# Filler matmuls on the tensor engine to hold the PE clock through the tail of attention, routing, and the starts of the expert and combine phases

A Trainium2 kernel in raw Bass, reviewed for correctness before it was run.

## The reference

~~~python
import numpy as np
import jax
import jax.numpy as jnp
def _softmax(x, axis=-1):
    return jax.nn.softmax(x, axis=axis)
def _gelu(x):
    return jax.nn.gelu(x, approximate=True)
def _silu(x):
    return jax.nn.silu(x)
def _sigmoid(x):
    return jax.nn.sigmoid(x)
def _layernorm(x, axis=-1, eps=1e-05):
    m = jnp.mean(x, axis=axis, keepdims=True)
    v = jnp.var(x, axis=axis, keepdims=True)
    return (x - m) / jnp.sqrt(v + eps)
def _scatter_add(tgt, idx, src, axis=0):
    return tgt.at[idx].add(src)
def _segment_sum(src, seg, n):
    return jax.ops.segment_sum(src, seg, n)
kernel_name = 'mk_seq_postln_d1_jaxref_r4_78abd4'
def setup_inputs(seed: int=0):
    np.random.seed(seed)
    _w = jnp.asarray
    def _L0_attn_setup():
        import jax, jax.numpy as jnp
        import numpy as np
        N_HEAD = 16
        LATENT = 32
        def _rotate_half(x):
            xe = x[..., ::2]
            xo = x[..., 1::2]
            return jnp.stack((-xo, xe), axis=-1).reshape(x.shape)
        def _rope_tables(T, latent_dim, dtype):
            inv_freq = 1.0 / 10000.0 ** (jnp.arange(0, latent_dim, 2, dtype=jnp.float32) / latent_dim)
            t = jnp.arange(T, dtype=jnp.float32)
            freqs = jnp.outer(t, inv_freq)
            cos = jnp.repeat(jnp.cos(freqs), 2, axis=-1)[:, :latent_dim]
            sin = jnp.repeat(jnp.sin(freqs), 2, axis=-1)[:, :latent_dim]
            return (cos.astype(dtype), sin.astype(dtype))
        key = jax.random.key(seed)
        ks = jax.random.split(key, 14)
        C = 256
        hd = C // N_HEAD
        L = LATENT
        s = 0.02
        return {'x': jax.random.normal(ks[0], (4, 512, C), jnp.float32), 'c_attn_w': jax.random.normal(ks[1], (3 * C, C), jnp.float32) * s, 'c_attn_b': jnp.zeros((3 * C,), jnp.float32), 'q2l_w': jax.random.normal(ks[2], (L, hd), jnp.float32) * s, 'q2l_b': jnp.zeros((L,), jnp.float32), 'kv2l_w': jax.random.normal(ks[3], (L, hd), jnp.float32) * s, 'kv2l_b': jnp.zeros((L,), jnp.float32), 'l2o_w': jax.random.normal(ks[4], (hd, L), jnp.float32) * s, 'l2o_b': jnp.zeros((hd,), jnp.float32), 'wqk_w': jax.random.normal(ks[5], (L, L), jnp.float32) * s, 'wqk_b': jnp.zeros((L,), jnp.float32), 'cproj_w': jax.random.normal(ks[6], (C, C), jnp.float32) * s, 'cproj_b': jnp.zeros((C,), jnp.float32)}
    _L0_attn_in = _L0_attn_setup()
    def _L0_ffn_setup():
        import jax, jax.numpy as jnp
        import numpy as np
        DIM = 256
        E = 8
        K = 2
        EPS = 1e-05
        def _ln(x, g, b):
            mu = jnp.mean(x, axis=-1, keepdims=True)
            var = jnp.mean(jnp.square(x - mu), axis=-1, keepdims=True)
            return (x - mu) * jax.lax.rsqrt(var + EPS) * g + b
        key = jax.random.key(seed)
        ks = jax.random.split(key, 8)
        H = 2 * DIM
        s_in = 1.0 / np.sqrt(DIM)
        s_h = 1.0 / np.sqrt(H)
        return {'x': jax.random.normal(ks[0], (2, 512, DIM), dtype=jnp.float32), 'gate_w': jax.random.uniform(ks[1], (DIM, E), minval=-s_in, maxval=s_in, dtype=jnp.float32), 'w1': jax.random.uniform(ks[2], (E, DIM, H), minval=-s_in, maxval=s_in, dtype=jnp.float32), 'b1': jax.random.uniform(ks[3], (E, H), minval=-s_in, maxval=s_in, dtype=jnp.float32), 'ln1_g': jnp.ones((E, H), dtype=jnp.float32), 'ln1_b': jnp.zeros((E, H), dtype=jnp.float32), 'w2': jax.random.uniform(ks[4], (E, H, DIM), minval=-s_h, maxval=s_h, dtype=jnp.float32), 'b2': jax.random.uniform(ks[5], (E, DIM), minval=-s_h, maxval=s_h, dtype=jnp.float32), 'ln_g': jnp.ones((DIM,), dtype=jnp.float32), 'ln_b': jnp.zeros((DIM,), dtype=jnp.float32)}
    _L0_ffn_in = _L0_ffn_setup()
    _d = {'L0_attn_x': _L0_attn_in['x'], 'L0_attn_c_attn_w': _L0_attn_in['c_attn_w'], 'L0_attn_c_attn_b': _L0_attn_in['c_attn_b'], 'L0_attn_q2l_w': _L0_attn_in['q2l_w'], 'L0_attn_q2l_b': _L0_attn_in['q2l_b'], 'L0_attn_kv2l_w': _L0_attn_in['kv2l_w'], 'L0_attn_kv2l_b': _L0_attn_in['kv2l_b'], 'L0_attn_l2o_w': _L0_attn_in['l2o_w'], 'L0_attn_l2o_b': _L0_attn_in['l2o_b'], 'L0_attn_wqk_w': _L0_attn_in['wqk_w'], 'L0_attn_wqk_b': _L0_attn_in['wqk_b'], 'L0_attn_cproj_w': _L0_attn_in['cproj_w'], 'L0_attn_cproj_b': _L0_attn_in['cproj_b'], 'L0_ffn_gate_w': _L0_ffn_in['gate_w'], 'L0_ffn_w1': _L0_ffn_in['w1'], 'L0_ffn_b1': _L0_ffn_in['b1'], 'L0_ffn_ln1_g': _L0_ffn_in['ln1_g'], 'L0_ffn_ln1_b': _L0_ffn_in['ln1_b'], 'L0_ffn_w2': _L0_ffn_in['w2'], 'L0_ffn_b2': _L0_ffn_in['b2'], 'L0_ffn_ln_g': _L0_ffn_in['ln_g'], 'L0_ffn_ln_b': _L0_ffn_in['ln_b']}
    _x0 = _d['L0_attn_x']
    _d['L0_attn_x'] = jax.random.normal(jax.random.fold_in(jax.random.key(seed), 1), (8, 1024, 256), dtype=_x0.dtype)
    del _x0
    return _d
def reference(L0_attn_x, L0_attn_c_attn_w, L0_attn_c_attn_b, L0_attn_q2l_w, L0_attn_q2l_b, L0_attn_kv2l_w, L0_attn_kv2l_b, L0_attn_l2o_w, L0_attn_l2o_b, L0_attn_wqk_w, L0_attn_wqk_b, L0_attn_cproj_w, L0_attn_cproj_b, L0_ffn_gate_w, L0_ffn_w1, L0_ffn_b1, L0_ffn_ln1_g, L0_ffn_ln1_b, L0_ffn_w2, L0_ffn_b2, L0_ffn_ln_g, L0_ffn_ln_b):
    def _L0_attn_ref(x, c_attn_w, c_attn_b, q2l_w, q2l_b, kv2l_w, kv2l_b, l2o_w, l2o_b, wqk_w, wqk_b, cproj_w, cproj_b):
        import jax, jax.numpy as jnp
        import numpy as np
        N_HEAD = 16
        LATENT = 32
        def _rotate_half(x):
            xe = x[..., ::2]
            xo = x[..., 1::2]
            return jnp.stack((-xo, xe), axis=-1).reshape(x.shape)
        def _rope_tables(T, latent_dim, dtype):
            inv_freq = 1.0 / 10000.0 ** (jnp.arange(0, latent_dim, 2, dtype=jnp.float32) / latent_dim)
            t = jnp.arange(T, dtype=jnp.float32)
            freqs = jnp.outer(t, inv_freq)
            cos = jnp.repeat(jnp.cos(freqs), 2, axis=-1)[:, :latent_dim]
            sin = jnp.repeat(jnp.sin(freqs), 2, axis=-1)[:, :latent_dim]
            return (cos.astype(dtype), sin.astype(dtype))
        B, T, C = x.shape
        H = N_HEAD
        hd = C // H
        L = q2l_w.shape[0]
        qkv = x @ c_attn_w.T + c_attn_b
        q, k, v = jnp.split(qkv, 3, axis=2)
        def heads(t):
            return t.reshape(B, T, H, hd).transpose(0, 2, 1, 3)
        q, k, v = (heads(q), heads(k), heads(v))
        q_lat = q @ q2l_w.T + q2l_b
        k_lat = k @ kv2l_w.T + kv2l_b
        v_lat = v @ kv2l_w.T + kv2l_b
        cos, sin = _rope_tables(T, L, x.dtype)
        cos = cos[None, None]
        sin = sin[None, None]
        q_lat = q_lat * cos + _rotate_half(q_lat) * sin
        k_lat = k_lat * cos + _rotate_half(k_lat) * sin
        q_for_k = q_lat @ wqk_w.T + wqk_b
        att = jnp.einsum('bhql,bhkl->bhqk', q_for_k, k_lat) * L ** (-0.5)
        causal = jnp.tril(jnp.ones((T, T), dtype=bool))
        att = jnp.where(causal[None, None], att, -jnp.inf)
        att = jax.nn.softmax(att, axis=-1)
        y_lat = jnp.einsum('bhqk,bhkl->bhql', att, v_lat)
        y = y_lat @ l2o_w.T + l2o_b
        y = y.transpose(0, 2, 1, 3).reshape(B, T, C)
        return y @ cproj_w.T + cproj_b
    def _L0_ffn_ref(x, gate_w, w1, b1, ln1_g, ln1_b, w2, b2, ln_g, ln_b):
        import jax, jax.numpy as jnp
        import numpy as np
        DIM = 256
        E = 8
        K = 2
        EPS = 1e-05
        def _ln(x, g, b):
            mu = jnp.mean(x, axis=-1, keepdims=True)
            var = jnp.mean(jnp.square(x - mu), axis=-1, keepdims=True)
            return (x - mu) * jax.lax.rsqrt(var + EPS) * g + b
        shape = x.shape
        xf = x.reshape(-1, shape[-1])
        gates = jax.nn.softmax(xf @ gate_w, axis=-1)
        topw, topi = jax.lax.top_k(gates, K)
        topw = topw / jnp.sum(topw, axis=-1, keepdims=True)
        combine = jnp.sum(topw[:, :, None] * jax.nn.one_hot(topi, E, dtype=xf.dtype), axis=1)
        h = jnp.einsum('td,edh->teh', xf, w1) + b1
        h = _ln(h, ln1_g, ln1_b)
        h = jax.nn.gelu(h, approximate=False)
        y = jnp.einsum('teh,ehd->ted', h, w2) + b2
        out = jnp.einsum('ted,te->td', y, combine)
        out = _ln(out + xf, ln_g, ln_b)
        return out.reshape(shape)
    x = L0_attn_x
    x = _layernorm(x + _L0_attn_ref(x, L0_attn_c_attn_w, L0_attn_c_attn_b, L0_attn_q2l_w, L0_attn_q2l_b, L0_attn_kv2l_w, L0_attn_kv2l_b, L0_attn_l2o_w, L0_attn_l2o_b, L0_attn_wqk_w, L0_attn_wqk_b, L0_attn_cproj_w, L0_attn_cproj_b), axis=-1)
    x = _layernorm(x + _L0_ffn_ref(x, L0_ffn_gate_w, L0_ffn_w1, L0_ffn_b1, L0_ffn_ln1_g, L0_ffn_ln1_b, L0_ffn_w2, L0_ffn_b2, L0_ffn_ln_g, L0_ffn_ln_b), axis=-1)
    return x
_drawn_inputs = setup_inputs
def setup_inputs(seed=0):
    import zlib
    import numpy as np
    out = dict(_drawn_inputs(seed))
    spreads = {'L0_attn_c_attn_b': (0.0, 0.8),
     'L0_attn_q2l_b': (0.0, 0.8),
     'L0_attn_kv2l_b': (0.0, 0.8),
     'L0_attn_l2o_b': (0.0, 0.1),
     'L0_attn_wqk_b': (0.0, 0.8),
     'L0_attn_cproj_b': (0.0, 0.1),
     'L0_ffn_ln1_g': (1.0, 0.2),
     'L0_ffn_ln1_b': (0.0, 0.569),
     'L0_ffn_ln_g': (1.0, 0.2),
     'L0_ffn_ln_b': (0.0, 0.1)}
    factors = {'L0_attn_c_attn_w': 8.0,
     'L0_attn_q2l_w': 8.0,
     'L0_attn_kv2l_w': 8.0,
     'L0_attn_l2o_w': 7.786,
     'L0_attn_wqk_w': 8.0,
     'L0_ffn_b1': 6.037,
     'L0_ffn_b2': 5.949}
    for name, (base, spread) in spreads.items():
        noise = np.random.default_rng([zlib.crc32(name.encode()), seed]).standard_normal(out[name].shape)
        drawn = base * np.exp(spread * noise) if base else spread * noise
        out[name] = jnp.asarray(drawn.astype(out[name].dtype))
    for name, factor in factors.items():
        out[name] = (out[name] * factor).astype(out[name].dtype)
    return out
~~~

## The kernel before

This version passed the check below.

Parts that the change does not touch are left out, as marked.

~~~python
from contextlib import ExitStack
import numpy as np
import concourse.bass as bass
from concourse import mybir
F32, F32R, BF16 = mybir.dt.float32, mybir.dt.float32r, mybir.dt.bfloat16
I32, U32 = mybir.dt.int32, mybir.dt.uint32
ACT = mybir.ActivationFunctionType
ALU = mybir.AluOpType
AX_X = mybir.AxisListType.X
P = 128
B, T, C = 8, 1024, 256
NH, HD, L = 16, 16, 32
HG = P // L
GROUPS = NH // HG
KC = C // P
TB = T // P
HALF = 512
E, H = 8, 512
FC = H // P
TILES = B * TB
MAX_TILES = 2 * TILES + E
HALF_TILES = MAX_TILES // 2
CAP = B * T + P
ROWS = E * CAP + E * P
CG = 4
BF16_BITS = ("mask", "before", "ones")
EPS = 1e-5
NEG = -1e30
STEPS = [(0, (0, 1)), (0, (2, 3)), (1, (0, 1)), (1, (2, 3)), (1, (4, 5)), (1, (6, 7))]
DIAG_STEPS = (0, 1, 4, 5)
UNITS = GROUPS * B
VW = HD + 1
def weight_phase(nc, dram, wts, consts, lat_dram, token_of_row, xs):
    with ExitStack() as ctx:
        sb = lambda name, shape, dt=F32: ctx.enter_context(nc.sbuf_tensor(name, shape, dt))
        sem = lambda name: ctx.enter_context(nc.semaphore(name))
        wn = sb("wn", [P, 6, C])
        bd_lat = sb("bd_lat", [P, 2, 2 * P])
        kv_bd = sb("kv_bd", [P, 2, P])
        lo_bd = sb("lo_bd", [P, 2, P])
        b_cols = sb("b_cols", [P, 6])
        lat_b = sb("lat_b", [P, 2])
        bv_rep = sb("bv_rep", [P, 2, P])
        kvb_rep = sb("kvb_rep", [P, 2, P])
        lo_b = sb("lo_b", [P, 1])
        wqk_raw = sb("wqk_raw", [P, P])
        qb_raw = sb("qb_raw", [P, 1])
        cproj_b = sb("cproj_b", [P, C])
# ... lines 49 to 52 left out
        lat_ps = [ctx.enter_context(nc.psum_tensor(f"lat_ps{i}", [P, HALF], F32)) for i in range(4)]
        vo_ps = [ctx.enter_context(nc.psum_tensor(f"vo_ps{i}", [P, HALF], F32)) for i in range(2)]
        m_ps = ctx.enter_context(nc.psum_tensor("m_ps", [P, HALF], F32))
        b_ps = ctx.enter_context(nc.psum_tensor("b_ps", [P, HALF], F32))
# ... lines 57 to 60 left out
        vo_b_ready, lat_kept = sem("vo_b_ready"), sem("lat_kept")
        block = ctx.enter_context(nc.Block())
        loads = [(wn, "w_nat"), (bd_lat, "bd_lat"), (kv_bd, "kv_bd"), (lo_bd, "lo_bd"), (b_cols, "b_cols"),
                 (lat_b, "lat_b"), (bv_rep, "bv_rep"), (kvb_rep, "kvb_rep"), (lo_b, "lo_b"),
                 (wqk_raw, "wqk_bd"), (qb_raw, "wqk_b"), (wts["cproj"], "cproj"), (cproj_b, "cproj_b")]
        tables = [(wts["gate"], "gate"), (consts["cos"], "cos"), (consts["sin"], "sin"),
                  (consts["ident"], "ident"), (consts["mask"], "mask")]
        @block.sync
        def _(sp):
# ... lines 70 to 162 left out
PLACES = {
# ... lines 164 to 170 left out
def attention_phase(nc, dram, wts, consts, xs, lat_dram, inv_dram, x1_dram, token_of_row, routes, tail, attention,
                    ffn):
    with ExitStack() as ctx:
        sb = lambda name, shape, dt=F32: attention.enter_context(nc.sbuf_tensor(name, shape, dt))
        sem = lambda name: ctx.enter_context(nc.semaphore(name))
# ... lines 176 to 196 left out
        ring = [ctx.enter_context(nc.psum_tensor(f"ring{i}", [P, HALF], F32)) for i in range(4)]
        sc = [attention.enter_context(nc.psum_tensor(f"scores_T{i}", [P, HALF], F32)) for i in range(3)]
        o_ps = attention.enter_context(nc.psum_tensor("o_ps", [P, HALF], F32))
# ... lines 200 to 231 left out
        def unit_items(n):
# ... lines 233 to 256 left out
            if n % 2:
                put("Y", ("Y", n))
            if g == 0 and b:
                put("X", *[("X", b, kc) for kc in range(KC)])
            if g == 0:
# ... lines 262 to 265 left out
            if g == GROUPS - 1:
# ... lines 267 to 269 left out
                ahead = 1 if b == B - 1 else 0
                at += [(first - ahead + pace * tb, ("ZT", b, tb)) for tb in range(TB)]
                put("NORM", ("NORM", b))
                put("STORE", ("STORE", b))
# ... lines 274 to 276 left out
            if n == 0:
                at.append((-25, ("TABLES", 0)))
            return [(24 * n + place, it) for place, it in at]
        def is_late(it):
            return (it[0] == "Y" and it[1] == UNITS - 1
                    or it[0] in ("C", "NORM", "NX", "ZT", "G", "STORE", "R", "CNT", "SCAT") and it[1] == B - 1)
        R_STEPS, R_CHOSEN, R_COUNTED = 22, 12, 15
        items = [it for _, it in sorted((p for n in range(UNITS) for p in unit_items(n)), key=lambda p: p[0])]
        main, late = [it for it in items if not is_late(it)], [it for it in items if is_late(it)]
        items = main + late
        RING = ("S", "U", "WQ", "MT", "C", "ZT", "G", "V", "CNT")
        ring_place = {it: i for i, it in enumerate(it for it in items if it[0] in RING)}
        def freed(it):
            kind = it[0]
            if kind == "S":
                return max_taken, 48 * it[1] + s_place[it[2:]] + 1
            if kind == "U":
                return u_ready[it[2]], 2 * it[1] + it[3] + 1
            if kind == "WQ":
                return q_lo_ready, 2 * it[1] + it[2] + 1
            if kind == "MT":
                return max_lo_ready, it[1] + 1
            if kind == "V":
                return v_ready, TB // 2 * it[1] + it[2] + 1
            if kind == "CNT":
                return routed, R_STEPS * it[1] + R_COUNTED
            signal = {"C": z_ready, "ZT": z_T_ready, "G": logits_ready}[kind]
            return signal, TB * it[1] + it[2] + 1
        ring_users = sorted(ring_place, key=lambda it: ring_place[it])
        def sync_items(sp, items):
            for it in items:
                kind, n = it[:2]
                if kind == "TABLES":
                    for dst, name in ((rank, "rank"), (base, "base"), (before, "before"), (ones, "ones"),
                                      (ids_f, "ids_f")):
                        sp.dma_start(dst[:], dram[name]).then_inc(tables, 16)
                elif kind == "LAT":
                    if n:
                        sp.wait_ge(u_ready[1], 2 * n)
                    sp.dma_start(lat_w[:].bitcast(F32), lat_dram[n % GROUPS]).then_inc(lat_loaded, 16)
                elif kind == "X":
                    kc = it[2]
                    if 2 * n + kc > KC:
                        sp.wait_ge(x_lo_ready, 2 * n + kc - KC)
                    sp.dma_start(x_raw[:], dram["xT"][n, P * kc:P * kc + P, :]).then_inc(x_loaded, 16)
# ... lines 322 to 326 left out
                elif kind == "STACK":
                    side, part = it[2:]
                    cols = slice(HALF * part, HALF * part + HALF)
                    sp.wait_ge((q_lo_ready, k_lo_ready)[side], 2 * n + part + 1)
                    held = n - (3 if side == 0 and part == 1 else 2)
                    if held >= 0:
                        sp.wait_ge(sc_full, 48 * held + ((16, 48), (32, 48))[side][part])
# ... lines 334 to 343 left out
                elif kind == "PACK":
                    sp.wait_ge(o_moved, 2 * n + 2)
                    if n % 4 == 0 and n >= 4:
                        sp.wait_ge(z_ready, TB * (n // GROUPS))
                    sp.dma_start(sums[:], o_sb[HD:P:32, :]).then_inc(sums_loaded, 16)
# ... lines 349 to 352 left out
                elif kind == "INV":
# ... lines 354 to 359 left out
                    sp.dma_start(inv_rep[row:row + P // 2, :],
                                 inv_dram[n].unsqueeze(1).to_broadcast([HG, HD, T])).then_inc(inv_spread, 16)
                elif kind == "RES":
                    if n:
# ... lines 364 to 369 left out
        def tensor_items(pe, items):
            for it in items:
# ... lines 372 to 377 left out
                if kind == "B":
# ... lines 379 to 385 left out
                    for j, (kb, q0, w, cols) in enumerate(blocks):
                        if t + j >= 3:
                            pe.wait_ge(exp_done, t + j - 2)
                        nc.tensor.matmul(sc[(t + j) % 3][:, HALF - w:HALF], k_stack[:, n % 2, h, P * kb:P * kb + P],
                                         q_stack[c][:, row_buf(n, c), h, q0 - HALF * c:q0 - HALF * c + w],
                                         start=True, stop=True).then_inc(sc_full, 1)
                elif kind == "PV":
                    s, j = it[2:]
# ... lines 394 to 400 left out
                    if s == 0 and g == 0 and j == 0:
                        pe.wait_ge(v_ready, TB // 2 * (b + 1))
                    if s in (0, 2) and j == 0 and 2 * n + c:
                        pe.wait_ge(o_moved, 2 * n + c)
                    for h in range(HG):
# ... lines 406 to 409 left out
                elif kind == "V":
                    if it[2] == 0 and n:
                        pe.wait_ge(x_lo_ready, KC * n)
                    for j in range(2):
# ... lines 414 to 420 left out
                elif kind == "U":
                    side, part = it[2:]
                    if side == 0 and part == 0:
                        if n >= GROUPS:
                            pe.wait_ge(x_lo_ready, KC * (n // GROUPS))
# ... lines 426 to 432 left out
                elif kind == "WQ":
                    part = it[2]
                    pe.wait_ge(rope_done[0], 2 * n + part + 1)
                    nc.tensor.matmul(out[:], wts["wqk"][:], u[0][:, HALF * part:HALF * part + HALF],
                                     start=True, stop=True).then_inc(ring_full, 1)
                elif kind == "S":
                    h, qb, part = it[2:]
                    if (h, qb, part) == row_parts[0]:
                        pe.wait_ge(stacked[0][0], 48 * n + 48)
                        pe.wait_ge(stacked[1][0], 48 * n + 48)
                    if (h, qb, part) == (0, 4, 0):
                        pe.wait_ge(stacked[0][1], 48 * n + 48)
                    if (h, qb, part) == (0, 4, 1):
                        pe.wait_ge(stacked[1][1], 48 * n + 48)
                    k0, k1 = HALF * part, min(HALF * part + HALF, P * (qb + 1))
                    nc.tensor.matmul(out[:, 0:k1 - k0], q_stack[qb // 4][0:3 * L, row_buf(n, qb // 4), h, P * (qb % 4):P * (qb % 4) + P],
                                     k_stack[0:3 * L, n % 2, h, k0:k1], start=True, stop=True).then_inc(ring_full, 1)
                elif kind == "MT":
                    pe.wait_ge(max_taken, 48 * n + 48)
                    nc.tensor.transpose(out[0:HG * TB, 0:P], neg_max[:, n % 2, :],
                                        consts["ident"][:]).then_inc(ring_full, 1)
                elif kind == "C":
                    tb = it[2]
                    if tb == 0:
                        pe.wait_ge(y_ready, 2 * n + 2)
                    for i in range(2):
                        last = nc.tensor.matmul(out[:, 0:C], y_T[:, i, P * tb:P * tb + P], wts["cproj"][:, i, :],
                                                start=i == 0, stop=i == 1)
                    last.then_inc(ring_full, 1)
                elif kind == "ZT":
                    tb = it[2]
                    pe.wait_ge(x1_ready, TB * n + tb + 1)
                    for kc in range(KC):
                        last = nc.tensor.transpose(out[:, P * kc:P * kc + P], z[:, tb, P * kc:P * kc + P],
                                                   consts["ident"][:])
                    last.then_inc(ring_full, 1)
                elif kind == "G":
                    tb = it[2]
                    pe.wait_ge(z_T_ready, TB * n + tb + 1)
                    for kc in range(KC):
                        last = nc.tensor.matmul(out[:, 0:E], z_T_of(n, tb)[:, P * kc:P * kc + P],
                                                wts["gate"][:, kc, :], start=kc == 0, stop=kc == KC - 1)
                    last.then_inc(ring_full, 1)
                elif kind == "CNT":
                    if n == 0:
                        pe.wait_ge(tables, 80)
                    pe.wait_ge(routed, R_STEPS * n + R_CHOSEN)
                    nc.tensor.matmul(out[:, 0:E * (TB + 1)], before[:], flat(chosen[:]), start=True, stop=False)
                    for tb in range(TB):
                        dst = out[:, E * (tb + 1):E * (TB + 1)].rearrange("p (t e) -> p t e", e=E)
                        last = nc.tensor.matmul(dst, ones[:], chosen[:, tb:tb + 1, :].to_broadcast([P, TB - tb, E]),
                                                start=False, stop=tb == TB - 1)
                    last.then_inc(ring_full, 1)
        def scalar_items(act, items):
            for it in items:
                kind, n = it[:2]
                if kind in RING:
                    place = ring_place[it]
                    src = ring[place % 4]
                if kind == "B":
                    s, h = it[2:]
                    t = 2 * (24 * n + HG * s + h)
                    if h == 0 and 6 * n + s >= 2:
                        act.wait_ge(pv_done, 2 * (6 * n + s - 1))
                    for j, (_, _, w, cols) in enumerate(step_blocks(s)[1]):
# ... lines 498 to 500 left out
                elif kind == "U":
                    side, part = it[2:]
                    act.wait_ge(ring_full, place + 1)
                    if part == 0 and n:
                        for signal in stacked[side]:
                            act.wait_ge(signal, 48 * n)
# ... lines 507 to 524 left out
                elif kind == "OE":
                    c = it[2]
                    act.wait_ge(pv_done, 12 * n + (4, 12)[c])
                    if c == 0 and n:
                        act.wait_ge(packed, 64 * n)
                        act.wait_ge(sums_loaded, 16 * n)
# ... lines 531 to 601 left out
        def vector_items(dve, items):
            for it in items:
# ... lines 604 to 633 left out
                elif kind == "S":
# ... lines 635 to 639 left out
                    if qb >= 4 and part == 0:
                        nc.vector.tensor_reduce(neg_part[:, n % 2, part_col], src[:], AX_X, ALU.max,
                                                negate=True).then_inc(max_taken, 1)
                    else:
                        if part == 1:
# ... lines 645 to 658 left out
                elif kind == "C":
# ... lines 660 to 667 left out
                    dve.wait_ge(stats_ready, done)
                    nc.vector.bn_aggr(z_mv[:, tb, :], z_stats[:, tb, :]).then_inc(mv_ready, 1)
                elif kind == "NX":
                    tb = it[2]
                    if tb == 0:
                        dve.wait_ge(rstd_ready, n + 1)
                    nc.vector.tensor_scalar(z[:, tb, :], z[:, tb, :], z_mv[:, tb, 0:1], z_rstd[:, tb:tb + 1],
                                            ALU.subtract, ALU.mult).then_inc(x1_ready, 1)
# ... lines 676 to 681 left out
                elif kind == "R":
# ... lines 683 to 691 left out
                    if i == 13:
                        dve.wait_ge(ring_full, ring_place["CNT", n] + 1)
                    if i == 19 and n:
                        dve.wait_ge(scattered, 16 * 2 * TB * n)
                    route_step(n, i).then_inc(routed, 1)
                elif kind == "W":
# ... lines 698 to 717 left out
        def gpsimd_items(pool, items, zero):
            for it in items:
# ... lines 720 to 736 left out
                elif kind == "ZB":
                    pool.wait_ge(res_loaded, 16 * n + 16)
                    nc.gpsimd.tensor_tensor(z[:], z[:], wts["z_bias"][:].unsqueeze(1).to_broadcast([P, TB, C]),
                                            ALU.add).then_inc(z_biased, 1)
                elif kind == "NORM":
                    pool.wait_ge(mv_ready, TB * n + TB)
                    nc.gpsimd.tensor_scalar(z_ve[:], z_mv[:, :, 1], EPS, None, ALU.add).then_inc(ve_ready, 1)
                    pool.wait_ge(ve_ready, n + 1)
                    nc.gpsimd.tensor_tensor(z_rstd[:], z_ve[:], half[:], ALU.pow).then_inc(rstd_ready, 1)
                elif kind == "W":
                    pool.wait_ge(w_hi_ready, hi_order.index(n) + 1)
# ... lines 748 to 750 left out
                                            ALU.subtract).then_inc(w_lo2_ready, 1)
                elif kind == "SCAT":
                    k, tb = it[2:]
                    if k == 0 and tb == 0:
                        pool.wait_ge(routed, R_STEPS * n + R_STEPS)
                    nc.gpsimd.indirect_dma_start(
                        token_of_row, bass.IndirectOffsetOnAxis(slot[:, k, tb:tb + 1], 0),
                        ids[:, k, tb, :], None).then_inc(scattered, 16)
        with nc.Block() as block:
            @block.sync
            def _(sp):
                sync_items(sp, main)
            @block.tensor
            def _(pe):
                tensor_items(pe, main)
            @block.scalar
            def _(act):
                scalar_items(act, main)
            @block.vector
            def _(dve):
                nc.vector.memset(v_ones[:], 1.0).then_inc(consts_set, 1)
                nc.vector.memset(o_ps[:], 0.0).then_inc(consts_set, 1)
                nc.vector.memset(chosen[:], 0.0).then_inc(chosen_set, 1)
                vector_items(dve, main)
            @block.gpsimd
            def _(pool):
                nc.gpsimd.memset(half[:], -0.5).then_inc(half_set, 1)
                pool.wait_ge(half_set, 1)
                nc.gpsimd.memset(k_stack[3 * L:3 * L + 2, :, :, :].bitcast(F32), 1.0).then_inc(consts_set, 1)
                pool.wait_ge(consts_set, 3)
                gpsimd_items(pool, main, pool.to_reg(0.0))
        attention.close()
        experts = expert_weights(ffn, nc, routes)
        scratch = ctx.enter_context(ExitStack())
        sb = lambda name, shape, dt=F32: scratch.enter_context(nc.sbuf_tensor(name, shape, dt))
        limit, slot_no, tile_row = (sb("limit", [P, TILES]), sb("slot_no", [P, MAX_TILES]),
                                    sb("tile_row", [P, MAX_TILES]))
        base0, rows2 = sb("base0", [P, E]), sb("rows2", [P, P])
        z_T_pair = [z_T, sb("z_T1", [P, C])]
        b_raw, b_hi, b_lo = sb("b_raw", [E, C]), sb("b_hi", [E, C], F32R), sb("b_lo", [E, C], F32R)
        over, tiles, ends = sb("over", [P, E, TILES]), sb("tiles", [P, E]), [sb(f"ends{k}", [P, E]) for k in range(2)]
        delta, count = sb("delta", [P, E]), sb("count", [P, E])
        past, expert_f, row_f = sb("past", [P, MAX_TILES, E]), sb("expert_f", [P, MAX_TILES]), sb("row_f", [P, MAX_TILES])
        w_tmp, w_sum = sb("w_tmp", [P, TILES]), sb("w_sum", [P, TILES])
        parts = [(w, e) for e in range(E) for w in ("w1", "w2")]
        w_loaded = [sem(f"w_loaded{i}") for i in range(len(parts))]
        w_hi_ready, w_lo_ready, w_lo2_ready = sem("e_hi_ready"), sem("e_lo_ready"), sem("e_lo2_ready")
        end_tables, b_loaded, ln1_loaded = sem("end_tables"), sem("b_loaded"), sem("ln1_loaded")
# ... lines 799 to 812 left out
        with nc.Block() as block:
            @block.sync
            def _(sp):
                sp.dma_start(b_raw[:], dram["b2"]).then_inc(b_loaded, 16)
                for dst, name in table_loads:
                    sp.dma_start(dst[:], dram[name]).then_inc(end_tables, 16)
                sync_items(sp, late)
                for name in ("ln1_g", "ln1_b"):
                    sp.dma_start(experts[name][:], dram[name]).then_inc(ln1_loaded, 16)
                sp.dma_start(experts["b1"][:], dram["b1"].unsqueeze(0).to_broadcast([P, E, H])).then_inc(ln1_loaded, 16)
                sp.wait_ge(b_zeroed, 1)
                sp.wait_ge(b_split, 1)
                for i, part in enumerate((b_hi, b_lo)):
                    sp.dma_start(experts["b2"][i:i + 1].bitcast(F32), part[:].bitcast(F32)).then_inc(b_kept, 16)
                sp.wait_ge(x1_stored, 16 * B)
                sp.wait_ge(b_kept, 32)
                sp.wait_ge(ln1_loaded, 48)
            @block.tensor
            def _(pe):
                tensor_items(pe, late)
            @block.scalar
            def _(act):
                for i in hi_order:
                    w, e = parts[i]
                    act.dma_start(experts[w + "_lo"][:, e, :].bitcast(F32), dram[w][:, e, :]).then_inc(w_loaded[i], 16)
                scalar_items(act, late_act)
                act.wait_ge(routed, R_STEPS * B)
                nc.scalar.activation(w_tmp[:], routes["weight"][:, 1, :], ACT.Exp).then_inc(diff_exp, 1)
            @block.vector
            def _(dve):
                nc.vector.memset(experts["b2"][:].bitcast(F32), 0.0).then_inc(b_zeroed, 1)
                vector_items(dve, late[:c_end])
                dve.wait_ge(end_tables, 16 * len(table_loads))
                nc.vector.tensor_copy(routes["ones2"][:], rows2[:])
                dve.wait_ge(b_loaded, 16)
                nc.vector.tensor_copy(b_hi[:], b_raw[:]).then_inc(b_split, 1)
# ... lines 849 to 857 left out
                then(nc.vector.tensor_tensor(count[:], base[:], base0[:], ALU.subtract))
                then(nc.vector.tensor_tensor(over[:], count[:].unsqueeze(2).to_broadcast([P, E, TILES]),
                                             limit[:].unsqueeze(1).to_broadcast([P, E, TILES]), ALU.is_gt))
                then(nc.vector.tensor_reduce(tiles[:], over[:], AX_X, ALU.add))
                nc.vector.tensor_scalar(delta[:], tiles[:], -float(P), float(CAP), ALU.mult, ALU.add)
                then(nc.vector.tensor_copy(ends[0][:], tiles[:]))
                at, s = 0, 1
                while s < E:
                    then(nc.vector.tensor_copy(ends[1 - at][:, 0:s], ends[at][:, 0:s]))
                    then(nc.vector.tensor_tensor(ends[1 - at][:, s:], ends[at][:, s:], ends[at][:, 0:E - s], ALU.add))
                    at, s = 1 - at, 2 * s
                tiles_by_expert = [P, MAX_TILES, E]
                then(nc.vector.tensor_tensor(past[:], slot_no[:].unsqueeze(2).to_broadcast(tiles_by_expert),
                                             ends[at][:].unsqueeze(1).to_broadcast(tiles_by_expert), ALU.is_ge))
                then(nc.vector.tensor_reduce(expert_f[:], past[:], AX_X, ALU.add))
                then(nc.vector.tensor_tensor(past[:], past[:], delta[:].unsqueeze(1).to_broadcast(tiles_by_expert), ALU.mult))
                then(nc.vector.tensor_reduce(row_f[:], past[:], AX_X, ALU.add))
                then(nc.vector.tensor_tensor(row_f[:], row_f[:], tile_row[:], ALU.add))
                nc.vector.tensor_copy(routes["row"][:], row_f[0:1, :])
                then(nc.vector.tensor_scalar(expert_f[:], expert_f[:], float(E - 1), None, ALU.min))
                nc.vector.tensor_copy(routes["expert"][:], expert_f[0:1, :])
                dve.wait_ge(diff_exp, 1)
# ... lines 880 to 886 left out
            def _(pool):
                gpsimd_items(pool, late_pool, None)
                pool.wait_ge(w_lo2_ready, len(parts) - 10)
                pool.wait_ge(scattered, 16 * 2 * TILES)
    return experts
def expert_weights(ctx, nc, routes):
    sb = lambda name, shape, dt=F32: ctx.enter_context(nc.sbuf_tensor(name, shape, dt))
# ... lines 894 to 898 left out
def expert_phase(nc, experts, routes, tail, x1_rows, token_of_row, y_rows):
    with ExitStack() as ctx:
        sb = lambda name, shape, dt=F32: ctx.enter_context(nc.sbuf_tensor(name, shape, dt))
        sem = lambda name: ctx.enter_context(nc.semaphore(name))
# ... lines 903 to 914 left out
        ps = lambda name: [ctx.enter_context(nc.psum_tensor(f"{name}{a}", [P, HALF], F32)) for a in range(2)]
        xt_ps, h_ps, ht_ps, y_ps = ps("xt_ps"), ps("h_ps"), ps("ht_ps"), ps("y_ps")
        tok = sb("tok", [P, 16, 2], I32)
        tok_loaded = [sem(f"tok_loaded{a}") for a in range(4)]
# ... lines 919 to 926 left out
        y_full, y_ready, half_set = sem("y_full"), sem("y_ready"), sem("e_half_set")
        block = ctx.enter_context(nc.Block())
        tile = lambda k: 0 <= k < MAX_TILES
        pairs = [slice(0, 2), slice(2, 4)]
# ... lines 931 to 954 left out
        @block.sync
        def _(sp):
            for j in range(MAX_TILES):
                row = sp.value_load(routes["row"][0:1, j:j + 1], min_val=0, max_val=ROWS - P)
                if j >= 4:
                    sp.wait_ge(tok_loaded[j % 4], 16 * (j // 4))
                if j >= 16:
                    sp.wait_ge(y_stored[j % 4], 16 * (j // 4 - 3))
                sp.dma_start(tok[:, j % 16, :], token_of_row[bass.ds(row, P), :]).then_inc(tok_loaded[j % 4], 16)
            for a in range(4):
                sp.wait_ge(tok_loaded[a], 16 * (MAX_TILES // 4))
        @block.tensor
        def _(pe):
            def expert(j):
                return pe.value_load(routes["expert"][0:1, j:j + 1], min_val=0, max_val=E - 1)
            for k in range(-4, MAX_TILES + 1):
                if tile(k):
                    pe.wait_ge(h_norm_ready, k + 1)
                    if k >= 2:
                        pe.wait_ge(g_done, FC * (k - 1))
                    for f in range(FC):
                        last = nc.tensor.transpose(ht_ps[k % 2][:, P * f:P * f + P], h_norm[k % 3][:, P * f:P * f + P],
                                                   routes["ident"][:])
                    last.then_inc(ht_full, 1)
                if tile(k - 1):
                    j = k - 1
                    e = expert(j)
                    if j >= 2:
                        pe.wait_ge(y_ready, j - 1)
                    for i, part in enumerate(pairs):
                        pe.wait_ge(g_lo_ready, 2 * j + i + 1)
                        for f in range(part.start, part.stop):
                            for a, w in ((g_hi, "w2_hi"), (g_hi, "w2_lo"), (g_lo, "w2_hi")):
                                nc.tensor.matmul(y_ps[j % 2][:, 0:C], a[j % 2][:, f, :],
                                                 experts[w][:, bass.ds(e, 1), C * f:C * f + C], start=f == 0 and a is g_hi and w == "w2_hi",
                                                 stop=False)
                    nc.tensor.matmul(y_ps[j % 2][:, 0:C], routes["ones2"][:], experts["b2"][:, bass.ds(e, 1), :],
                                     start=False, stop=True).then_inc(y_full, 1)
                if tile(k + 4):
                    j = k + 4
# ... lines 995 to 997 left out
                    for kc in range(KC):
                        last = nc.tensor.transpose(xt_ps[j % 2][:, P * kc:P * kc + P], x_in[j % 4][:, P * kc:P * kc + P],
                                                   routes["ident"][:])
                    last.then_inc(xt_full, 1)
                if tile(k + 3):
# ... lines 1003 to 1007 left out
                    for kc in range(KC):
                        for a, w in ((x_hi, "w1_hi"), (x_hi, "w1_lo"), (x_lo, "w1_hi")):
                            last = nc.tensor.matmul(h_ps[j % 2][:], a[j % 2][:, kc, :],
                                                    experts[w][:, bass.ds(e, 1), H * kc:H * kc + H],
                                                    start=kc == 0 and a is x_hi and w == "w1_hi",
                                                    stop=kc == KC - 1 and a is x_lo)
                    last.then_inc(h_full, 1)
        @block.scalar
        def _(act):
            for k in range(-4, MAX_TILES + 1):
# ... lines 1018 to 1031 left out
                if tile(k - 1):
                    j = k - 1
                    act.wait_ge(y_full, j + 1)
                    if j >= 4:
                        act.wait_ge(y_stored[j % 4], 16 * (j // 4))
                    nc.scalar.activation(y_out[j % 4], y_ps[j % 2][:, 0:C], ACT.Identity).then_inc(y_ready, 1)
                if tile(k + 4):
                    j = k + 4
# ... lines 1040 to 1084 left out
def combine_phase(nc, dram, routes, x1_dram, y_rows, out):
    with ExitStack() as ctx:
        sb = lambda name, shape, dt=F32: ctx.enter_context(nc.sbuf_tensor(name, shape, dt))
        sem = lambda name: ctx.enter_context(nc.semaphore(name))
# ... lines 1089 to 1103 left out
        f_ps = [[ctx.enter_context(nc.psum_tensor(f"f_ps{a}_{i}", [P, HALF], F32)) for i in range(CG // 2)]
                for a in range(3)]
        xb_ps = [ctx.enter_context(nc.psum_tensor(f"xb_ps{i}", [P, HALF], F32)) for i in range(CG // 2)]
        xb = lambda t: xb_ps[t // 2][:, C * (t % 2):C * (t % 2) + C]
        f = lambda n, t: f_ps[n % 3][t // 2][:, C * (t % 2):C * (t % 2) + C]
        gb_loaded, diag_ready = sem("gb_loaded"), sem("diag_ready")
# ... lines 1110 to 1121 left out
        tiles_of = lambda m: m.rearrange("(n t p) c -> n p t c", t=CG, p=P)
        block = ctx.enter_context(nc.Block())
        @block.sync
        def _(sp):
# ... lines 1126 to 1129 left out
                    if n >= 3:
                        sp.wait_ge(mixed, CG * (n - 2))
                        sp.wait_ge(xb_ready, CG * (n - 2))
                    sp.dma_start(x1[n % 3][:], tiles_of(x1_dram)[n]).then_inc(x1_loaded[n % 3], 16)
                    for k in range(2):
                        src = tiles_of(y_rows[B * T * k:B * T * (k + 1), :])[n]
                        sp.dma_start(y[k][n % 3][:], src).then_inc(y_loaded[n % 3], 16)
                if n >= 3:
                    m = n - 3
                    sp.wait_ge(out_ready, CG * (m + 1))
                    sp.dma_start(tiles_of(out)[m], o[m % 2][:]).then_inc(stored[m % 2], 16)
            for a in range(2):
                sp.wait_ge(stored[a], 16 * n_groups // 2)
        @block.tensor
        def _(pe):
            for n in range(n_groups):
                pe.wait_ge(x1_loaded[n % 3], 16 * (n // 3 + 1))
                pe.wait_ge(diag_ready, 2 * CG * (n + 1))
                pe.wait_ge(y_loaded[n % 3], 16 * 2 * (n // 3 + 1))
                if n >= 3:
                    pe.wait_ge(scaled, CG * (n - 2))
                for t in range(CG):
                    nc.tensor.matmul(f(n, t), routes["ident"][:], x1[n % 3][:, t, :], start=True, stop=False)
                    for k in range(2):
                        last = nc.tensor.matmul(f(n, t), diag[n % 2][:, t, k, :], y[k][n % 3][:, t, :],
                                                start=False, stop=k == 1)
                    last.then_inc(mixed, 1)
                if n == 0:
                    pe.wait_ge(gb_loaded, 32)
                    pe.wait_ge(row0_set, 2)
                if n >= 1:
                    pe.wait_ge(v_done, CG * n)
                for t in range(CG):
                    nc.tensor.matmul(xb(t), routes["ident"][:], x1[n % 3][:, t, :], start=True, stop=False)
                    nc.tensor.matmul(xb(t), row0[:], b_rep[:], start=False, stop=True).then_inc(xb_ready, 1)
        @block.vector
        def _(dve):
# ... lines 1167 to 1256 left out
def tail_buffers(ctx, nc):
    sb = lambda name, shape, dt=F32: ctx.enter_context(nc.sbuf_tensor(name, shape, dt))
# ... lines 1259 to 1270 left out
def attention_weights(ctx, nc, routes, tail):
    sb = lambda name, shape, dt=F32: ctx.enter_context(nc.sbuf_tensor(name, shape, dt))
# ... lines 1273 to 1279 left out
def build(nc, dram, out):
    dram = {k: ap.bitcast(BF16) if k in BF16_BITS else ap for k, ap in dram.items()}
    x1 = nc.dram_tensor("x1", (B, T, C), F32).ap()
    token_of_row = nc.dram_tensor("token_of_row", (ROWS, 2), I32).ap()
    y_rows = nc.dram_tensor("y_rows", (2 * B * T + ROWS, C), F32).ap()
    lat = nc.dram_tensor("lat_split", (GROUPS, P, KC, 2, 2, P), F32).ap()
    inv = nc.dram_tensor("inv_sums", (UNITS, HG, T), F32).ap()
    with ExitStack() as ctx:
        sb = lambda name, shape, dt=F32: ctx.enter_context(nc.sbuf_tensor(name, shape, dt))
# ... lines 1289 to 1321 left out
def rope_tables():
# ... lines 1323 to 1325 left out
    sin = np.repeat(np.sin(freq), 2, axis=1).T * np.tile(np.array([-1, 1], np.float32), L // 2)[:, None]
# ... lines 1327 to 1335 left out
def layouts(i):
# ... lines 1337 to 1347 left out
    d = {
# ... lines 1349 to 1355 left out
        "kvb_rep": rows(np.repeat(np.tile(a["L0_attn_kv2l_b"], 8)[:, None], P, 1)),
        "lo_b": np.tile(a["L0_attn_l2o_b"], 8)[:, None],
# ... lines 1358 to 1364 left out
def kernel(**inputs):
# ... lines 1366 to 1369 left out
    dram = {k: nc.dram_tensor("in_" + k, v.shape, mybir.dt.from_np(v.dtype), kind="ExternalInput").ap()
            for k, v in arrays.items()}
    out = nc.dram_tensor("out", (B, T, C), F32, kind="ExternalOutput").ap()
# ... lines 1373 to 1376 left out
~~~

## The change

The PE clock drops when the tensor engine sits idle, so the change fills known idle stretches with throwaway identity matmuls issued by a new helper, `keep_clock`. Their results go to a PSUM bank nobody reads: a finished ring bank at the end of the main block, a dedicated `spare` bank in the late block, and `y_ps[1]` and `xb_ps[0]` before those banks are first used. In the late block some fillers are paced by semaphores that already exist (`mv_ready`, `rstd_ready`, `scattered`), so that they spread over the wait. No result should change.

~~~diff
--- before.py
+++ after.py
@@ -29,8 +29,13 @@
 STEPS = [(0, (0, 1)), (0, (2, 3)), (1, (0, 1)), (1, (2, 3)), (1, (4, 5)), (1, (6, 7))]
 DIAG_STEPS = (0, 1, 4, 5)
 UNITS = GROUPS * B
 VW = HD + 1
+def keep_clock(nc, routes, out, columns):
+    for at in range(0, columns, HALF):
+        w = min(HALF, columns - at)
+        nc.tensor.matmul(out[:, 0:w], routes["ident"][:], routes["ident"][:].unsqueeze(1).to_broadcast([P, w // P, P]),
+                         start=True, stop=True)
 def weight_phase(nc, dram, wts, consts, lat_dram, token_of_row, xs):
     with ExitStack() as ctx:
         sb = lambda name, shape, dt=F32: ctx.enter_context(nc.sbuf_tensor(name, shape, dt))
         sem = lambda name: ctx.enter_context(nc.semaphore(name))
@@ -302,8 +307,9 @@
                 return routed, R_STEPS * it[1] + R_COUNTED
             signal = {"C": z_ready, "ZT": z_T_ready, "G": logits_ready}[kind]
             return signal, TB * it[1] + it[2] + 1
         ring_users = sorted(ring_place, key=lambda it: ring_place[it])
+        spare = [ring[max(ring_place["S", UNITS - 1, *it] for it in row_parts) % 4]]
         def sync_items(sp, items):
             for it in items:
                 kind, n = it[:2]
                 if kind == "TABLES":
@@ -452,16 +458,23 @@
                     nc.tensor.transpose(out[0:HG * TB, 0:P], neg_max[:, n % 2, :],
                                         consts["ident"][:]).then_inc(ring_full, 1)
                 elif kind == "C":
                     tb = it[2]
+                    if tb == 0 and n == B - 1:
+                        keep_clock(nc, routes, spare[0], 2 * HALF)
                     if tb == 0:
                         pe.wait_ge(y_ready, 2 * n + 2)
                     for i in range(2):
                         last = nc.tensor.matmul(out[:, 0:C], y_T[:, i, P * tb:P * tb + P], wts["cproj"][:, i, :],
                                                 start=i == 0, stop=i == 1)
                     last.then_inc(ring_full, 1)
                 elif kind == "ZT":
                     tb = it[2]
+                    if tb == 0 and n == B - 1:
+                        pe.wait_ge(mv_ready, TB * B)
+                        keep_clock(nc, routes, spare[0], 4 * HALF)
+                        pe.wait_ge(rstd_ready, B)
+                        keep_clock(nc, routes, spare[0], HALF)
                     pe.wait_ge(x1_ready, TB * n + tb + 1)
                     for kc in range(KC):
                         last = nc.tensor.transpose(out[:, P * kc:P * kc + P], z[:, tb, P * kc:P * kc + P],
                                                    consts["ident"][:])
@@ -472,8 +485,10 @@
                     for kc in range(KC):
                         last = nc.tensor.matmul(out[:, 0:E], z_T_of(n, tb)[:, P * kc:P * kc + P],
                                                 wts["gate"][:, kc, :], start=kc == 0, stop=kc == KC - 1)
                     last.then_inc(ring_full, 1)
+                    if n == B - 1:
+                        keep_clock(nc, routes, spare[0], HALF)
                 elif kind == "CNT":
                     if n == 0:
                         pe.wait_ge(tables, 80)
                     pe.wait_ge(routed, R_STEPS * n + R_CHOSEN)
@@ -762,8 +777,9 @@
                 sync_items(sp, main)
             @block.tensor
             def _(pe):
                 tensor_items(pe, main)
+                keep_clock(nc, routes, spare[0], 5 * HALF)
             @block.scalar
             def _(act):
                 scalar_items(act, main)
             @block.vector
@@ -779,8 +795,9 @@
                 nc.gpsimd.memset(k_stack[3 * L:3 * L + 2, :, :, :].bitcast(F32), 1.0).then_inc(consts_set, 1)
                 pool.wait_ge(consts_set, 3)
                 gpsimd_items(pool, main, pool.to_reg(0.0))
         attention.close()
+        spare[0] = ctx.enter_context(nc.psum_tensor("spare", [P, HALF], F32))
         experts = expert_weights(ffn, nc, routes)
         scratch = ctx.enter_context(ExitStack())
         sb = lambda name, shape, dt=F32: scratch.enter_context(nc.sbuf_tensor(name, shape, dt))
         limit, slot_no, tile_row = (sb("limit", [P, TILES]), sb("slot_no", [P, MAX_TILES]),
@@ -829,8 +846,11 @@
                 sp.wait_ge(ln1_loaded, 48)
             @block.tensor
             def _(pe):
                 tensor_items(pe, late)
+                for i in range(2 * TB):
+                    pe.wait_ge(scattered, 16 * (2 * TB * (B - 1) + i + 1))
+                    keep_clock(nc, routes, spare[0], HALF + P)
             @block.scalar
             def _(act):
                 for i in hi_order:
                     w, e = parts[i]
@@ -966,8 +986,9 @@
         @block.tensor
         def _(pe):
             def expert(j):
                 return pe.value_load(routes["expert"][0:1, j:j + 1], min_val=0, max_val=E - 1)
+            keep_clock(nc, routes, y_ps[1], 5 * HALF)
             for k in range(-4, MAX_TILES + 1):
                 if tile(k):
                     pe.wait_ge(h_norm_ready, k + 1)
                     if k >= 2:
@@ -1141,8 +1162,9 @@
             for a in range(2):
                 sp.wait_ge(stored[a], 16 * n_groups // 2)
         @block.tensor
         def _(pe):
+            keep_clock(nc, routes, xb_ps[0], 8 * HALF)
             for n in range(n_groups):
                 pe.wait_ge(x1_loaded[n % 3], 16 * (n // 3 + 1))
                 pe.wait_ge(diag_ready, 2 * CG * (n + 1))
                 pe.wait_ge(y_loaded[n % 3], 16 * 2 * (n // 3 + 1))
~~~

## The check

The check is the build for the chip, then a run in the instruction-level simulator with its race detector on. The run must end, and the outputs must be finite and agree with the reference within bounds. The ways it can end:

A. it passes
B. a data race: two accesses to the same memory (SBUF, PSUM or DRAM) that nothing orders, a PSUM bank conflict among them
C. a semaphore race: a wait that different increments can meet, or an increment or clear that is not ordered with a wait and can change what the wait sees
D. deadlock or hang: instructions wait on each other for ever, whether the build finds the cycle, the simulator stops, or the run times out
E. NaN or inf turns up in an output or on the way
F. wrong values: finite, but they differ from the reference by more than the check allows
G. a read of memory that was never written or still holds another tile's data, or an access out of bounds
H. the build refuses the kernel: no space, an operand or instruction that the hardware rules do not allow, or a check of the builder such as low-precision accumulation
I. the chip stops the program with an error

## The review, before the run

**Late loop on `scattered` (least trust).** PE now runs `pe.wait_ge(scattered, 16 * (2 * TB * (B - 1) + i + 1))` for i = 0..15, which gives targets 1808, 1824, ..., 2048. The total is right: 2·TILES = 128 scatters at 16 each make 2048, so the loop cannot hang.

The producers are the trouble. `SCAT` waits only once, under `if k == 0 and tb == 0`, and then Pool issues 16 `indirect_dma_start(...).then_inc(scattered, 16)` with no wait between them. The last batch starts from 1792, because DVE waits for `16 * 2 * TB * n` at step 19. From there, up to 256 increments from 16 transfers in flight share one semaphore.

The value 1808 can be one whole scatter or pieces of several. The Trainium skill's "DMA: Bandwidth & Descriptors" says that transfers in flight on one semaphore can satisfy a wait before the intended one has landed, and that sharing a queue does not order completions. Fifteen of the sixteen waits are ambiguous in this way; only 2048 is not.

The older waits on `scattered` use only batch totals, with nothing further in flight. Elsewhere the kernel avoids the pattern. `w_loaded` has one semaphore per load. The token loader waits `sp.wait_ge(tok_loaded[j % 4], 16 * (j // 4))` before issuing another load on that semaphore, although buffer reuse is already covered by `y_stored`. The PE loop protects no data, so values stay right, but a check on semaphore waits has reason to object.

**End of main, `ring[... % 4]`.** The bank belongs to the last `S` of the last unit. DVE reads it and increments `max_taken`. PE has already passed `pe.wait_ge(max_taken, 48 * n + 48)` in the last `MT`, so that read is ordered. The remaining risk is four or more ring users after that `S` in `main`, which would hand the bank to another reader. `MT` is one, and the places of `CNT`, `ZT` and `G` for B-2 are left out. This is a small data-race risk.

**`spare` bank in the late block.** `attention.close()` frees three `sc` banks and `o_ps`. Ring (4) plus `spare` (1) fits in 8. `spare[0]` is reassigned before `tensor_items(pe, late)` is traced, so late code uses the new bank. The old readers belong to the earlier Block; the passing version already reuses attention SBUF across that boundary.

**`mv_ready` and `rstd_ready` waits.** `mv_ready` reaches TB·B = 64 after the last `C`, and `rstd_ready` reaches B after the last `NORM`. The existing `x1_ready` wait in `ZT` already depends on both through `NX`, so no new cycle appears. Each has a single in-order producer.

**`y_ps[1]` and `xb_ps[0]`.** Each is filled before its first real use. The real groups open with `start=True` on the same engine, and readers wait for `y_full` or `xb_ready`. PE writes land in program order, so the overwrites are safe. No accumulation group is open in any filled bank.

**`routes["ident"]`.** Main now reads it. `consts["ident"]` is loaded in the weight phase and is still used by late `ZT` after `attention.close()`. `attention_weights` also takes `routes`, so the two are very probably one tensor. If they were not, this would be an unwritten read.

**Shapes.** Every column count is a multiple of 128, and `HALF + P` splits into 512 and 128. Each write stays within one bank. The moving operand is `[P, w // P, P]` against a flat `[P, w]` output. The expert matmuls already mix a `[P, 1, C]` operand with a `[P, C]` output, so a rank difference seems accepted.

**Numerics.** No filler result is read.

Chances: A 22%, B 8%, C 60%, D 2%, E 1%, F 1%, G 2%, H 3%, I 1%.

Forecast: C.

## The result

The version failed with a semaphore race.

~~~text
SemaphoreRace: PE (I-23877) waits for semaphore $166 scattered >= 1808, which can be met by Pool (I-24218) (incremented it to 1808) and also by Pool (I-24260) (incremented it to 2032): on hardware the wait may pass after either.
~~~

## The repair

A later version passed the same check. Against the failing version:

~~~diff
--- before.py
+++ after.py
@@ -841,21 +841,20 @@
                 sp.wait_ge(b_split, 1)
                 for i, part in enumerate((b_hi, b_lo)):
                     sp.dma_start(experts["b2"][i:i + 1].bitcast(F32), part[:].bitcast(F32)).then_inc(b_kept, 16)
                 sp.wait_ge(x1_stored, 16 * B)
                 sp.wait_ge(b_kept, 32)
                 sp.wait_ge(ln1_loaded, 48)
             @block.tensor
             def _(pe):
                 tensor_items(pe, late)
-                for i in range(2 * TB):
-                    pe.wait_ge(scattered, 16 * (2 * TB * (B - 1) + i + 1))
-                    keep_clock(nc, routes, spare[0], HALF + P)
+                pe.wait_ge(routed, R_STEPS * B)
+                keep_clock(nc, routes, spare[0], 20 * HALF)
             @block.scalar
             def _(act):
                 for i in hi_order:
                     w, e = parts[i]
                     act.dma_start(experts[w + "_lo"][:, e, :].bitcast(F32), dram[w][:, e, :]).then_inc(w_loaded[i], 16)
                 scalar_items(act, late_act)
                 act.wait_ge(routed, R_STEPS * B)
                 nc.scalar.activation(w_tmp[:], routes["weight"][:, 1, :], ACT.Exp).then_inc(diff_exp, 1)
             @block.vector
~~~

## Why

The fault is in the loop added at the end of the late tensor block:

`for i in range(2 * TB):`
`pe.wait_ge(scattered, 16 * (2 * TB * (B - 1) + i + 1))`

With TB = 8 and B = 8, the base 16·16·7 is 1792. The targets are therefore 1808, 1824, ..., 2048, one for each scatter of the last batch.

The increments come from Pool, in `nc.gpsimd.indirect_dma_start(...).then_inc(scattered, 16)`. The only wait in `SCAT` is `pool.wait_ge(routed, R_STEPS * n + R_STEPS)`, and only when `k == 0 and tb == 0`. The sixteen scatters of the last batch are therefore issued with nothing between them that waits for an earlier one to finish.

The base of 1792 is firm. For n = 7, DVE passes `dve.wait_ge(scattered, 16 * 2 * TB * n)`, which is 1792, before it can finish the routing steps that Pool waits for. All earlier batches have landed before the last one begins, so the ambiguity lies inside the last sixteen.

From 1792, with each scatter counted as one increment of 16 as in the message, whichever scatter completes first brings the semaphore to 1808. In the simulated run Pool I-24218 did so. I-24260 brought it to 2032, which is 1792 + 15·16, so it was the fifteenth increment of that batch. No semaphore wait orders its completion after I-24218's. Had it completed first, it would have met the same wait.

PE's wait for 1808 is the first trip of the loop, i = 0, and that is the wait the message names. By the same arithmetic the trips i = 1 to 14 are ambiguous too, because each asks for fewer than all sixteen increments. The last trip asks for 2048, the full total, which only all sixteen together can reach.

The repair is a single hunk. It deletes the loop and puts `pe.wait_ge(routed, R_STEPS * B)` in front of one `keep_clock(nc, routes, spare[0], 20 * HALF)`. The target is 22·8 = 176. In the printed code `routed` is raised by one per step, from `route_step(n, i).then_inc(routed, 1)` on DVE, and 176 is its full total. The ScalarE block already waits for the same value.

The deleted waits were the fault, so removing them cures it. They protected no data, so no ordering that a result needs was lost, and `pool.wait_ge(scattered, 16 * 2 * TILES)` still holds the block until every scatter has landed.

What changes is the pacing. The filler amount is the same, since 16·(512 + 128) and 20·512 are both 10240 columns. It now runs in one stretch once routing is complete, instead of being spread over the scatters. How that affects the clock is not shown.

The `keep_clock(nc, routes, spare[0], 20 * HALF)` line only keeps the filler and has no part in removing the race. The other fillers are unchanged in the passing version: the end of main, `C`, `ZT`, `G`, `y_ps[1]` and `xb_ps[0]`. They were not the cause.

The evidence does not settle why the message pairs the first increment with the fifteenth and not with the second or the last. It also does not show whether the checker would have reported the other fourteen waits.

## On a chip

On a chip a wait below 2048 could pass on increments of another scatter or of several, as the Trainium skill's "DMA: Bandwidth & Descriptors" says of transfers in flight that share one semaphore. By the code the harm would be to timing only, because behind each wait stand two filler matmuls into `spare`, which nothing shown reads, and both the last PE wait and Pool's closing wait ask for the full 2048. No chip run is shown.

## The review in hindsight

The review named the fault and chose the right letter. The deciding step was to set the sixteen targets against the producer: "`SCAT` waits only once, under `if k == 0 and tb == 0`", and then sixteen scatters are issued with no wait between them. It fixed the base at 1792 and saw that only 2048 is unambiguous. The tool's 1808 and 2032 both lie inside that batch.

It also kept two questions apart: whether the wait guards data, and whether the wait has a single meaning. It wrote "The PE loop protects no data, so values stay right" and still forecast the semaphore race, which is the distinction this case turns on.

The main other suspicion was a data race on the ring bank at the end of main; data races in all were given 8%. The later version passed with that line unchanged, so the check found no fault in it. No real flaw stands out in the argument.

## What to carry to other kernels

When a new wait is placed on an existing DMA semaphore, list every transfer that can be in flight on it and ask whether the target is the settled count plus the increments of all of them. A smaller target above the settled count can be met by a different transfer, or by pieces of several, if nothing orders their completions, even when all were issued from one queue in order. Here the checker rejected such a wait although it only paced throwaway work. For pacing, look first for a semaphore raised by the compute instructions of one engine (DMAs issued in order from one queue do not count as such), or for a batch total with nothing further in flight.
